# A change to a kernel

A Trainium2 kernel in Tile for eight cores. Each change is traced through the code before it is run; then its result is given, and at the end why.

## The inputs

From the reference program:

~~~python
kernel_name = 'mk_adaln_ffn_d1_seqx_r4_b4e9ee'
~~~

The reference program's inputs, by name, type and shape, before any split over the cores:

~~~text
x: bfloat16 [32, 64, 512]
cond_1024: bfloat16 [32, 256]
L0_cond_W3: bfloat16 [256, 512]
L0_cond_b3: bfloat16 [512]
L0_cond_W2: bfloat16 [512, 512]
L0_cond_b2: bfloat16 [512]
L0_ffn_W_fc: bfloat16 [2048, 512]
L0_ffn_W_proj: bfloat16 [512, 2048]
~~~

## The kernel

This version passes the check below.

~~~python
import concourse.bass as bass
import concourse.tile as tile
from concourse import mybir
from concourse.libnrt import PhysicalAddress, get_dma_mask_from_physical, logical_to_physical_core_id
from concourse.masks import make_identity
BF = mybir.dt.bfloat16
F32 = mybir.dt.float32
ALU = mybir.AluOpType
ACT = mybir.ActivationFunctionType
ENG = mybir.EngineType
ALL = ("core_a", "core_b", "hbm")
GROUPS = [list(range(8))]
PIECES = [(0, 0, 512), (1, 0, 256), (1, 256, 512)]
def chip_of(arm):
    me = arm.logical % 8
    phys = [logical_to_physical_core_id(arm.logical - me + r, arm.node_id_4, trn_type="TRN2") for r in range(8)]
    return me, [PhysicalAddress.from_phys(p) for p in phys]
def lowest(mask, n):
    got = 0
    while n:
        low = mask & -mask
        got, mask, n = got | low, mask ^ low, n - 1
    return got
def input_shard_spec():
    return {
        "x": (ALL, None, None),
        "cond_1024": (ALL, None),
        "L0_ffn_W_fc": (ALL, None),
        "L0_ffn_W_proj": (None, ALL),
    }
def kernel(tc, ins, outs):
    nc = tc.nc
    out = outs[0]
    x, cond = ins["x"], ins["cond_1024"]
    W3, b3, W2, b2 = (ins["L0_cond_" + k] for k in ("W3", "b3", "W2", "b2"))
    wfc, wpj = ins["L0_ffn_W_fc"], ins["L0_ffn_W_proj"]
    with tc.sbuf_pool(name="sb", bufs=1) as sb, tc.psum_pool(name="ps", bufs=8) as ps:
        mine = [sb.tile([128, 512], BF, name=f"mine{c}") for c in range(4)]
        every = [sb.tile([128, 8, 512], BF, name=f"every{c}") for c in range(4)]
        ot = [sb.tile([128, c1 - c0], BF, name=f"ot{i}") for i, (t, c0, c1) in enumerate(PIECES)]
        fin = [sb.tile([128, 8, c1 - c0], BF, name=f"fin{i}") for i, (t, c0, c1) in enumerate(PIECES)]
        wf = [sb.tile([128, 512], BF, name=f"wf{j}") for j in range(2)]
        wp = sb.tile([128, 4, 256], BF, name="wp")
        rows = sb.tile([16, 128], BF, name="rows")
        xt = sb.tile([128, 2, 512], BF, name="xt")
        W3t = sb.tile([128, 2, 512], BF, name="W3t")
        W2t = sb.tile([128, 4, 512], BF, name="W2t")
        ident = sb.tile([128, 128], BF, name="ident")
        make_identity(nc, ident[:])
        gmean = sb.tile([128, 128], BF, name="gmean")
        ones = sb.tile([128, 1], BF, name="ones")
        mix = sb.tile([128, 128], BF, name="mix")
        with tc.manual_schedule(engines={ENG.SP, ENG.Activation, ENG.DVE}):
            for j in range(2):
                nc.sync.dma_start(out=wf[j][:], in_=wfc[j * 128:(j + 1) * 128, :])
            nc.sync.dma_start(out=xt[:], in_=x.rearrange("b s d -> (b s) d").rearrange("(t p) d -> p t d", p=128))
            nc.scalar.dma_start(out=rows[0:8, :], in_=cond.rearrange("b (k p) -> (b k) p", p=128))
            nc.scalar.dma_start(out=rows[8:12, :], in_=b3.rearrange("(k p) -> k p", p=128))
            nc.scalar.dma_start(out=rows[12:16, :], in_=b2.rearrange("(k p) -> k p", p=128))
            nc.scalar.preload_act_table(ACT.Sqrt)
            nc.sync.dma_start(out=W3t[:], in_=W3.rearrange("(k p) d -> p k d", p=128))
            nc.sync.dma_start(out=W2t[:], in_=W2.rearrange("(k p) d -> p k d", p=128))
            nc.sync.dma_start(out=wp[:], in_=wpj.rearrange("(i p) h -> p i h", p=128))
            first = nc.sync.partition_id() == 0
            nc.vector.memset(gmean[:], 0.0)
            for a in range(2):
                nc.vector.memset(gmean[a * 64:(a + 1) * 64, a * 64:(a + 1) * 64], 1.0 / 128)
            nc.vector.memset(ones[:], 1.0)
            nc.vector.tensor_scalar(mix[:], ident[:], 64.0, None, op0=ALU.mult)
            for a in range(2):
                blk = mix[a * 64:(a + 1) * 64, a * 64:(a + 1) * 64]
                nc.vector.tensor_scalar(blk, blk, 1.0, None, op0=ALU.add)
        blocks = [[wf[j][:, k * 128:(k + 1) * 128] for k in range(4)] for j in range(2)]
        blocks += [[wp[:, i, k * 128:(k + 1) * 128] for i in range(4)] for k in range(2)]
        a2, sg, sc, m = ([sb.tile([128, 512], BF, name=f"{n}{c}") for c in range(4)] for n in ("a2", "sg", "sc", "m"))
        pt, pm = [None] * 4, [None] * 4
        def turn(c):
            pt[c] = ps.tile([128, 512], BF, name="pt", tag="work")
            for i, blk in enumerate(blocks[c]):
                nc.tensor.transpose(pt[c][:, i * 128:(i + 1) * 128], blk, ident[:])
            nc.scalar.activation(a2[c][:], pt[c][:], ACT.Abs, scale=2.0)
            nc.scalar.activation(sg[c][:], pt[c][:], ACT.Sign)
        def mean(c):
            pm[c] = ps.tile([128, 512], F32, name="pm", tag="work")
            nc.tensor.matmul(pm[c][:], lhsT=gmean[:], rhs=a2[c][:], start=True, stop=True)
        def ternary(c):
            nc.vector.tensor_scalar(sc[c][:], pm[c][:], 1e-8, None, op0=ALU.max)
            nc.vector.tensor_tensor(m[c][:], a2[c][:], sc[c][:], op=ALU.is_gt)
            nc.vector.tensor_tensor(m[c][:], m[c][:], sg[c][:], op=ALU.mult)
            nc.vector.tensor_tensor(mine[c][:], m[c][:], sc[c][:], op=ALU.mult)
        colT = sb.tile([128, 8], BF, name="colT")
        bias = sb.tile([128, 8], F32, name="bias")
        qe = sb.tile([128, 4, 4], F32, name="qe")
        xx = sb.tile([128, 4, 256], BF, name="xx")
        y = sb.tile([128, 4, 256], BF, name="y")
        h2 = sb.tile([128, 16, 256], BF, name="h2")
        sq = sb.tile([128, 16, 256], BF, name="sq")
        rs = sb.tile([128, 2], F32, name="rs")
        px, py = [None] * 4, [None] * 4
        with tc.collective(replica_groups=GROUPS, shared_outs=[e[:] for e in every + fin],
                           sems=4 + len(PIECES)) as cc:
            with tc.manual_schedule(engines={ENG.PE, ENG.Activation, ENG.DVE}):
                turn(0)
                mean(0)
                turn(1)
                ternary(0)
                mean(1)
                prow = ps.tile([128, 16], BF, name="prow", tag="work")
                nc.tensor.transpose(prow[:], rows[:], ident[0:16, 0:16])
                nc.vector.tensor_copy(colT[:], prow[:, 0:8])
                nc.vector.tensor_copy(bias[:], prow[:, 8:16])
                ternary(1)
                for dc in range(4):
                    px[dc] = ps.tile([128, 256], F32, name="px", tag="work")
                    for t in range(2):
                        nc.tensor.matmul(px[dc][:, t * 128:(t + 1) * 128], lhsT=xt[:, t, dc * 128:(dc + 1) * 128],
                                         rhs=mix[:], start=True, stop=True)
                pq = ps.tile([128, 4, 4], F32, name="pq", tag="work")
                cq = colT[:].rearrange("p (b k) -> p k b", k=2)
                for dc in range(4):
                    for k in range(2):
                        nc.tensor.matmul(pq[:, dc, :], lhsT=W3t[:, k, dc * 128:(dc + 1) * 128], rhs=cq[:, k, :],
                                         start=(k == 0), stop=(k == 1))
                    nc.scalar.activation(qe[:, dc, :], pq[:, dc, :], ACT.Relu, bias=bias[:, dc:dc + 1])
                    nc.vector.tensor_tensor(
                        xx[:, dc, :].rearrange("p (b s) -> p b s", s=64),
                        px[dc][:].rearrange("p (b s) -> p b s", s=64),
                        qe[:, dc, :].unsqueeze(2).to_broadcast([128, 4, 64]), op=ALU.mult)
                for dc in range(4):
                    for ec in range(4):
                        if dc == 0:
                            py[ec] = ps.tile([128, 256], F32, name="py", tag="work")
                        nc.tensor.matmul(py[ec][:], lhsT=W2t[:, dc, ec * 128:(ec + 1) * 128], rhs=xx[:, dc, :],
                                         start=(dc == 0), stop=(dc == 3))
                for ec in range(4):
                    nc.scalar.activation(y[:, ec, :], py[ec][:], ACT.Relu, bias=bias[:, 4 + ec:5 + ec])
                turn(2)
                mean(2)
                turn(3)
                ternary(2)
                mean(3)
                ternary(3)
                for c in range(4):
                    inc = cc.remote_dma_broadcast_einops(every[c][:], mine[c][:], remote_sem=cc.sems[c],
                                                         repeat="R p f -> S p R f")
                    cc.wait_inc(cc.sems[c], inc, acquire=[every[c][:]])
                for c in range(16):
                    ph = ps.tile([128, 256], F32, name="ph", tag="work")
                    for dk in range(4):
                        nc.tensor.matmul(ph[:], lhsT=every[c // 8][:, c % 8, dk * 128:(dk + 1) * 128], rhs=y[:, dk, :],
                                         start=(dk == 0), stop=(dk == 3))
                    r = sb.tile([128, 256], BF, name="r", tag="r", bufs=3)
                    nc.scalar.activation(r[:], ph[:], ACT.Relu)
                    nc.vector.tensor_tensor(h2[:, c, :], r[:], r[:], op=ALU.mult)
                    nc.vector.tensor_tensor(sq[:, c, :], h2[:, c, :], h2[:, c, :], op=ALU.mult)
                for i, (t, c0, c1) in enumerate(PIECES):
                    po = ps.tile([128, c1 - c0], F32, name="po", tag="work")
                    for c in range(16):
                        nc.tensor.matmul(po[:], lhsT=h2[:, c, t * 128:(t + 1) * 128],
                                         rhs=every[2 + c // 8][:, c % 8, c0:c1],
                                         start=(c == 0), stop=(c == 15))
                        if i == 0 and c == 12:
                            pss = ps.tile([128, 2], F32, name="pss", tag="work")
                            for u in range(2):
                                for e in range(16):
                                    nc.tensor.matmul(pss[:, u:u + 1], lhsT=sq[:, e, u * 128:(u + 1) * 128],
                                                     rhs=ones[:], start=(e == 0), stop=(e == 15))
                            nc.vector.tensor_scalar(rs[:], pss[:], 1.0 / 2048, 1.1920928955078125e-07,
                                                    op0=ALU.mult, op1=ALU.add)
                            nc.scalar.activation(rs[:], rs[:], ACT.Sqrt)
                            nc.vector.reciprocal(rs[:], rs[:])
                    nc.vector.scalar_tensor_tensor(out=ot[i][:], in0=po[:], scalar=rs[:, t:t + 1],
                                                   in1=xt[:, t, c0:c1], op0=ALU.mult, op1=ALU.add)
            ov = out.rearrange("b s d -> (b s) d").rearrange("(r t p) d -> p r t d", r=8, p=128)
            for i, (t, c0, c1) in enumerate(PIECES):
                for arm in tc.SwitchCoreId([ENG.Pool]):
                    me, cores = chip_of(arm)
                    if me:
                        cc.remote_dma(fin[i][:, me, :], ot[i][:], remote_sem=cc.sems[4 + i], pid=cores[0].pnc,
                                      routing_id=cores[0].rid,
                                      dma_engine_mask=lowest(get_dma_mask_from_physical(cores[me].phys, cores[0].phys), 8))
                    else:
                        cc.wait_inc(cc.sems[4 + i], 7 * 8, acquire=[fin[i][:]])
                nc.sync.dma_start(out=ov[:, 0, t, c0:c1], in_=ot[i][:])
                nc.sync.dma_start(out=ov[:, 1:, t, c0:c1], in_=fin[i][:, 1:, :], cond=first,
                                  bounds_check="skip_entire_dma")
~~~

## The check

Each version is built for the chip and then run in the instruction-level simulator with its race detector on. The run must end, and the outputs must be finite and agree with the reference within bounds. A version can fail by a data race, a semaphore race, a deadlock, NaN or inf, wrong values, a read of memory that it has not written, or a refusal by the build. The simulator fills memory that was never written with NaN and refuses most reads of bytes that still belong to an earlier tile. Tile gives a tile its slot at its first write; tiles of one tag take their slots in the order in which the code first writes them, while other ready work may be reordered; a deadlock over slots is found when the kernel is built. The race detector takes semaphore waits and drains, with what follows from them, as order. Queue order serves between TensorE's matmuls and transposes, except in the row-tile case below; on another engine it does not order a compute instruction's write after an earlier compute instruction's read, whatever the distance. It also counts as data races, when nothing orders them, two engines on one PSUM bank and 32-partition quadrant, reads included; two matmuls from different row tiles of one tiling mode into one bank and quadrant; and two Pool instructions in which different Q7 cores both read or both write the same 16 partitions, the cores being counted from each operand's start partition. A wait on an engine's compute instruction covers its earlier compute instructions. Most reads of SBUF or PSUM bytes last written under another tensor's name are refused, padding included.

## Change 1, to the kernel above

~~~diff
--- before.py
+++ after.py
@@ -10,7 +10,7 @@
 ENG = mybir.EngineType
 ALL = ("core_a", "core_b", "hbm")
 GROUPS = [list(range(8))]
-PIECES = [(0, 0, 512), (1, 0, 256), (1, 256, 512)]
+PIECES = [(0, 0, 512), (1, 0, 256), (1, 256, 384), (1, 384, 512)]
 def chip_of(arm):
     me = arm.logical % 8
     phys = [logical_to_physical_core_id(arm.logical - me + r, arm.node_id_4, trn_type="TRN2") for r in range(8)]
@@ -50,15 +50,16 @@
         gmean = sb.tile([128, 128], BF, name="gmean")
         ones = sb.tile([128, 1], BF, name="ones")
         mix = sb.tile([128, 128], BF, name="mix")
+        for dst, src in ((rows[0:8, :], cond.rearrange("b (k p) -> (b k) p", p=128)),
+                         (rows[8:12, :], b3.rearrange("(k p) -> k p", p=128)),
+                         (rows[12:16, :], b2.rearrange("(k p) -> k p", p=128))):
+            nc.gpsimd.dma_start(out=dst, in_=src)
         with tc.manual_schedule(engines={ENG.SP, ENG.Activation, ENG.DVE}):
-            for j in range(2):
-                nc.sync.dma_start(out=wf[j][:], in_=wfc[j * 128:(j + 1) * 128, :])
+            nc.scalar.preload_act_table(ACT.Sqrt)
+            nc.sync.dma_start(out=wf[0][:], in_=wfc[0:128, :])
             nc.sync.dma_start(out=xt[:], in_=x.rearrange("b s d -> (b s) d").rearrange("(t p) d -> p t d", p=128))
-            nc.scalar.dma_start(out=rows[0:8, :], in_=cond.rearrange("b (k p) -> (b k) p", p=128))
-            nc.scalar.dma_start(out=rows[8:12, :], in_=b3.rearrange("(k p) -> k p", p=128))
-            nc.scalar.dma_start(out=rows[12:16, :], in_=b2.rearrange("(k p) -> k p", p=128))
-            nc.scalar.preload_act_table(ACT.Sqrt)
             nc.sync.dma_start(out=W3t[:], in_=W3.rearrange("(k p) d -> p k d", p=128))
+            nc.sync.dma_start(out=wf[1][:], in_=wfc[128:256, :])
             nc.sync.dma_start(out=W2t[:], in_=W2.rearrange("(k p) d -> p k d", p=128))
             nc.sync.dma_start(out=wp[:], in_=wpj.rearrange("(i p) h -> p i h", p=128))
             first = nc.sync.partition_id() == 0
@@ -73,97 +74,138 @@
         blocks = [[wf[j][:, k * 128:(k + 1) * 128] for k in range(4)] for j in range(2)]
         blocks += [[wp[:, i, k * 128:(k + 1) * 128] for i in range(4)] for k in range(2)]
         a2, sg, sc, m = ([sb.tile([128, 512], BF, name=f"{n}{c}") for c in range(4)] for n in ("a2", "sg", "sc", "m"))
-        pt, pm = [None] * 4, [None] * 4
-        def turn(c):
-            pt[c] = ps.tile([128, 512], BF, name="pt", tag="work")
-            for i, blk in enumerate(blocks[c]):
-                nc.tensor.transpose(pt[c][:, i * 128:(i + 1) * 128], blk, ident[:])
-            nc.scalar.activation(a2[c][:], pt[c][:], ACT.Abs, scale=2.0)
-            nc.scalar.activation(sg[c][:], pt[c][:], ACT.Sign)
-        def mean(c):
-            pm[c] = ps.tile([128, 512], F32, name="pm", tag="work")
-            nc.tensor.matmul(pm[c][:], lhsT=gmean[:], rhs=a2[c][:], start=True, stop=True)
-        def ternary(c):
-            nc.vector.tensor_scalar(sc[c][:], pm[c][:], 1e-8, None, op0=ALU.max)
-            nc.vector.tensor_tensor(m[c][:], a2[c][:], sc[c][:], op=ALU.is_gt)
-            nc.vector.tensor_tensor(m[c][:], m[c][:], sg[c][:], op=ALU.mult)
-            nc.vector.tensor_tensor(mine[c][:], m[c][:], sc[c][:], op=ALU.mult)
         colT = sb.tile([128, 8], BF, name="colT")
         bias = sb.tile([128, 8], F32, name="bias")
         qe = sb.tile([128, 4, 4], F32, name="qe")
         xx = sb.tile([128, 4, 256], BF, name="xx")
         y = sb.tile([128, 4, 256], BF, name="y")
-        h2 = sb.tile([128, 16, 256], BF, name="h2")
-        sq = sb.tile([128, 16, 256], BF, name="sq")
+        r = [sb.tile([128, 256], BF, name=f"r{c}") for c in range(16)]
+        h2 = [sb.tile([128, 256], BF, name=f"h{c}") for c in range(16)]
+        sq = [sb.tile([128, 256], BF, name=f"sq{c}") for c in range(16)]
         rs = sb.tile([128, 2], F32, name="rs")
-        px, py = [None] * 4, [None] * 4
+        def bank(shape, dtype=F32):
+            return ps.tile(shape, dtype, name="bank", tag="bank")
+        pt, pm, px, py = [None] * 4, [None] * 4, [None] * 2, [None] * 4
+        pt[0], pm[0] = bank([128, 512], BF), bank([128, 512])
+        prow, pq = bank([128, 16], BF), bank([128, 4, 4])
+        pt[1], pm[1] = bank([128, 512], BF), bank([128, 512])
+        px = [bank([128, 2, 256]) for _ in range(2)]
+        def warm(p, n):
+            for _ in range(n):
+                nc.tensor.matmul(p[:, 0:128], lhsT=gmean[:], rhs=gmean[:], start=True, stop=True)
+        def turn(c):
+            for i, blk in enumerate(blocks[c]):
+                nc.tensor.transpose(pt[c][:, i * 128:(i + 1) * 128], blk, ident[:])
+        def absolute(c):
+            nc.scalar.activation(a2[c][:], pt[c][:], ACT.Abs, scale=2.0)
+        def sign(c):
+            nc.scalar.activation(sg[c][:], pt[c][:], ACT.Sign)
+        def mean(c):
+            nc.tensor.matmul(pm[c][:], lhsT=gmean[:], rhs=a2[c][:], start=True, stop=True)
+        def floor(c):
+            nc.vector.tensor_scalar(sc[c][:], pm[c][:], 1e-8, None, op0=ALU.max)
+        def ternary(c):
+            nc.vector.tensor_tensor(m[c][:], a2[c][:], sc[c][:], op=ALU.is_gt)
+            nc.vector.tensor_tensor(m[c][:], m[c][:], sg[c][:], op=ALU.mult)
+            nc.vector.tensor_tensor(mine[c][:], m[c][:], sc[c][:], op=ALU.mult)
         with tc.collective(replica_groups=GROUPS, shared_outs=[e[:] for e in every + fin],
                            sems=4 + len(PIECES)) as cc:
             with tc.manual_schedule(engines={ENG.PE, ENG.Activation, ENG.DVE}):
+                warm(pm[0], 17)
                 turn(0)
+                absolute(0)
+                sign(0)
+                warm(pm[0], 6)
+                for dc in range(4):
+                    for t in range(2):
+                        nc.tensor.matmul(px[dc // 2][:, dc % 2, t * 128:(t + 1) * 128],
+                                         lhsT=xt[:, t, dc * 128:(dc + 1) * 128], rhs=mix[:], start=True, stop=True)
                 mean(0)
-                turn(1)
-                ternary(0)
-                mean(1)
-                prow = ps.tile([128, 16], BF, name="prow", tag="work")
+                floor(0)
                 nc.tensor.transpose(prow[:], rows[:], ident[0:16, 0:16])
                 nc.vector.tensor_copy(colT[:], prow[:, 0:8])
                 nc.vector.tensor_copy(bias[:], prow[:, 8:16])
-                ternary(1)
-                for dc in range(4):
-                    px[dc] = ps.tile([128, 256], F32, name="px", tag="work")
-                    for t in range(2):
-                        nc.tensor.matmul(px[dc][:, t * 128:(t + 1) * 128], lhsT=xt[:, t, dc * 128:(dc + 1) * 128],
-                                         rhs=mix[:], start=True, stop=True)
-                pq = ps.tile([128, 4, 4], F32, name="pq", tag="work")
+                ternary(0)
+                turn(1)
+                absolute(1)
                 cq = colT[:].rearrange("p (b k) -> p k b", k=2)
                 for dc in range(4):
                     for k in range(2):
                         nc.tensor.matmul(pq[:, dc, :], lhsT=W3t[:, k, dc * 128:(dc + 1) * 128], rhs=cq[:, k, :],
                                          start=(k == 0), stop=(k == 1))
+                for dc in range(4):
                     nc.scalar.activation(qe[:, dc, :], pq[:, dc, :], ACT.Relu, bias=bias[:, dc:dc + 1])
                     nc.vector.tensor_tensor(
                         xx[:, dc, :].rearrange("p (b s) -> p b s", s=64),
-                        px[dc][:].rearrange("p (b s) -> p b s", s=64),
+                        px[dc // 2][:, dc % 2, :].rearrange("p (b s) -> p b s", s=64),
                         qe[:, dc, :].unsqueeze(2).to_broadcast([128, 4, 64]), op=ALU.mult)
+                sign(1)
+                mean(1)
+                floor(1)
+                ternary(1)
                 for dc in range(4):
                     for ec in range(4):
                         if dc == 0:
-                            py[ec] = ps.tile([128, 256], F32, name="py", tag="work")
+                            py[ec] = bank([128, 256])
                         nc.tensor.matmul(py[ec][:], lhsT=W2t[:, dc, ec * 128:(ec + 1) * 128], rhs=xx[:, dc, :],
                                          start=(dc == 0), stop=(dc == 3))
                 for ec in range(4):
                     nc.scalar.activation(y[:, ec, :], py[ec][:], ACT.Relu, bias=bias[:, 4 + ec:5 + ec])
+                pt[2], pm[2], pt[3], pm[3] = bank([128, 512], BF), bank([128, 512]), bank([128, 512], BF), bank([128, 512])
                 turn(2)
+                turn(3)
+                absolute(2)
+                sign(2)
                 mean(2)
-                turn(3)
+                floor(2)
                 ternary(2)
-                mean(3)
-                ternary(3)
                 for c in range(4):
                     inc = cc.remote_dma_broadcast_einops(every[c][:], mine[c][:], remote_sem=cc.sems[c],
                                                          repeat="R p f -> S p R f")
                     cc.wait_inc(cc.sems[c], inc, acquire=[every[c][:]])
-                for c in range(16):
-                    ph = ps.tile([128, 256], F32, name="ph", tag="work")
+                def fc(c):
+                    ph = bank([128, 256])
                     for dk in range(4):
                         nc.tensor.matmul(ph[:], lhsT=every[c // 8][:, c % 8, dk * 128:(dk + 1) * 128], rhs=y[:, dk, :],
                                          start=(dk == 0), stop=(dk == 3))
-                    r = sb.tile([128, 256], BF, name="r", tag="r", bufs=3)
-                    nc.scalar.activation(r[:], ph[:], ACT.Relu)
-                    nc.vector.tensor_tensor(h2[:, c, :], r[:], r[:], op=ALU.mult)
-                    nc.vector.tensor_tensor(sq[:, c, :], h2[:, c, :], h2[:, c, :], op=ALU.mult)
+                    nc.scalar.activation(r[c][:], ph[:], ACT.Relu)
+                def square(c):
+                    nc.vector.tensor_tensor(h2[c][:], r[c][:], r[c][:], op=ALU.mult)
+                def fourth(c, act):
+                    if act:
+                        nc.scalar.activation(sq[c][:], h2[c][:], ACT.Square)
+                    else:
+                        nc.vector.tensor_tensor(sq[c][:], h2[c][:], h2[c][:], op=ALU.mult)
+                fc(0)
+                fc(1)
+                absolute(3)
+                sign(3)
+                mean(3)
+                floor(3)
+                ternary(3)
+                for c in range(2, 16):
+                    fc(c)
+                    square(c - 2)
+                    if c >= 9:
+                        fourth(2 * (c - 9), False)
+                        fourth(2 * (c - 9) + 1, True) if 2 * (c - 9) + 1 < c - 3 else None
+                square(14)
+                square(15)
+                done = {2 * (c - 9) for c in range(9, 16)} | {2 * (c - 9) + 1 for c in range(9, 16) if 2 * (c - 9) + 1 < c - 3}
+                for c in range(16):
+                    if c not in done:
+                        fourth(c, c % 2 == 1)
                 for i, (t, c0, c1) in enumerate(PIECES):
-                    po = ps.tile([128, c1 - c0], F32, name="po", tag="work")
+                    po = bank([128, c1 - c0])
                     for c in range(16):
-                        nc.tensor.matmul(po[:], lhsT=h2[:, c, t * 128:(t + 1) * 128],
+                        nc.tensor.matmul(po[:], lhsT=h2[c][:, t * 128:(t + 1) * 128],
                                          rhs=every[2 + c // 8][:, c % 8, c0:c1],
                                          start=(c == 0), stop=(c == 15))
                         if i == 0 and c == 12:
-                            pss = ps.tile([128, 2], F32, name="pss", tag="work")
+                            pss = bank([128, 2])
                             for u in range(2):
                                 for e in range(16):
-                                    nc.tensor.matmul(pss[:, u:u + 1], lhsT=sq[:, e, u * 128:(u + 1) * 128],
+                                    nc.tensor.matmul(pss[:, u:u + 1], lhsT=sq[e][:, u * 128:(u + 1) * 128],
                                                      rhs=ones[:], start=(e == 0), stop=(e == 15))
                             nc.vector.tensor_scalar(rs[:], pss[:], 1.0 / 2048, 1.1920928955078125e-07,
                                                     op0=ALU.mult, op1=ALU.add)
@@ -181,6 +223,6 @@
                                       dma_engine_mask=lowest(get_dma_mask_from_physical(cores[me].phys, cores[0].phys), 8))
                     else:
                         cc.wait_inc(cc.sems[4 + i], 7 * 8, acquire=[fin[i][:]])
-                nc.sync.dma_start(out=ov[:, 0, t, c0:c1], in_=ot[i][:])
+                nc.scalar.dma_start(out=ov[:, 0, t, c0:c1], in_=ot[i][:])
                 nc.sync.dma_start(out=ov[:, 1:, t, c0:c1], in_=fin[i][:, 1:, :], cond=first,
                                   bounds_check="skip_entire_dma")
~~~

### Trace

1. The diff, hunk by hunk.
 - `PIECES`: four entries instead of three; piece 1 keeps columns 0:256, and 256:512 is cut into two widths of 128. This touches `ot`, `fin`, `po` and `sems=4 + len(PIECES)`.
 - Loads: the three `rows` DMAs move to gpsimd, the table preload moves to the front, and `wf[1]` loads after `W3t`.
 - Buffers: `r`, `h2`, `sq` become 16 separate [128, 256] tiles each. All PSUM tiles go through `bank(...)` under one tag `bank`, with 8 slots.
 - Helpers: `turn` is split into `turn`, `absolute`, `sign`; `ternary` is split into `floor`, `ternary`; `warm` is new.
 - Body: matmuls and stages are reordered, and chunk 3's work moves past the broadcast loop, after `fc(1)`. `fourth` may run on ScalarE.
 - Tail: the local output store moves from the sync to the scalar queue.

2. Pieces. `ot` widths are 512, 256, 128, 128, and `fin` uses 8 × 1024 × 2 = 16384 bytes per partition, as before. `cc.sems[4 + i]` for i = 0..3 gives indices 4..7, and `sems` is 8. Each wait is `7 * 8`, from seven senders. The column ranges cover t = 1 once. Closed by `sems=4 + len(PIECES)`.

3. Loads. `rows[0:8]`, `[8:12]`, `[12:16]` fill all 16 partitions before `nc.tensor.transpose(prow[:], rows[:], ident[0:16, 0:16])`. The DMAs have no cast, and the Trainium skill's DMA page allows plain DMAs from GpSimd. `wf[0]` and `wf[1]` together cover rows 0:256 of `wfc`. Nothing is left unwritten here.

4. PSUM slots. Do eight `bank` slots suffice in first-write order? The order is `pm[0]` (through `warm(pm[0], 17)`), `pt[0]`, `px[0]`, `px[1]`, `prow`, `pt[1]`, `pq`, `pm[1]`: eight tiles. The ninth is `py[0]`, and by then the last readers precede it in code: `sign(0)`, `floor(0)`, the two `prow` copies, the `qe` activations, the `xx` multiplies, `sign(1)`, `floor(1)`. Four `py` take four slots, then `pt[2]`, `pt[3]`, `pm[2]` take three more. `py` is freed by the `y` activations. `ph` for `fc(0)` and `fc(1)` and then `pm[3]` find slots, since `pt[2]` and `pm[2]` end at `sign(2)` and `floor(2)`. No slot waits on a later reader.

5. Accumulation. `warm` writes `pm[0][:, 0:128]` with start and stop, and `mean(0)` later overwrites the whole bank with `start=True`. `px[dc // 2]` is [128, 2, 256] fp32, exactly 2048 bytes, one bank; its four single-matmul groups sit at disjoint columns and do not accumulate across each other. A later `start=True` clears bits, not data, per the Trainium skill's PSUM page. `pq` groups run k = 0, 1 in full before the next dc. `pss` has its own bank inside the open `po` group. These close.

6. Chunks 0 and 1. `absolute(0)` writes `a2[0]`, `mean(0)` reads it, `floor(0)` writes `sc[0]`, `ternary(0)` writes `mine[0]`. Chunk 1 runs `turn(1)`, `absolute(1)`, `sign(1)`, `mean(1)`, `floor(1)`, `ternary(1)`. Each producer is written before its reader.

7. Chunks 2 and 3 against the broadcast. After `y` the code has `turn(2)`, `turn(3)`, `absolute(2)`, `sign(2)`, `mean(2)`, `floor(2)`, `ternary(2)`. Then comes the unchanged loop: `for c in range(4):` with `cc.remote_dma_broadcast_einops(every[c][:], mine[c][:], remote_sem=cc.sems[c], ...)`. Trips 0, 1, 2 read `mine[0]`, `mine[1]`, `mine[2]`, all written above.
 Trip 3 reads `mine[3]`. Who writes it? Only `nc.vector.tensor_tensor(mine[c][:], m[c][:], sc[c][:], op=ALU.mult)` in `ternary(3)`, and the calls `absolute(3)`, `sign(3)`, `mean(3)`, `floor(3)`, `ternary(3)` stand after `fc(1)`, below the loop.

8. Could dependency tracking still put `ternary(3)` first? Dependencies follow the traced order: the broadcast's read of `mine[3]` comes first, the write second, so the edge is write-after-read and holds `ternary(3)` back until the broadcast has read. `mine[3]` has `bufs=1`, its own name, and no earlier write of any kind. Python's `def fc` does not defer the loop: the loop runs immediately when it is reached. In the old code `ternary(3)` stood before the loop, so that order was what made the read valid. The source of broadcast 3 is therefore a tile that has not even a slot, as a slot comes with the first write. This is followed to failure: a read of memory never written, on every core and every schedule.

9. What form does it take? A tile read before its first write has no producer and no slot, so the read itself is the fault. Were it let through, `every[3]` would hold NaN fill and the last `po` groups (c = 8..15 use `every[2 + c // 8]`, that is `every[3]`) would turn NaN. The unwritten read precedes that.

10. The fc loop. c = 2 squares `r[0]`; c = 9 squares 7 and does `fourth(0)`, `fourth(1)` since 1 < 6; c = 13 does 8 and 9 since 9 < 10; c = 14 does 10 only, as 11 < 11 is false; c = 15 squares 13 and does 12. `done` is the even values 0..12 plus 1, 3, 5, 7, 9; the rest, 11, 13, 14, 15, follow `square(15)`. Every `sq` is written once, after its `h2`, and before the `pss` matmuls. No fault.

11. Tail. `nc.scalar.dma_start` of `ot[i]` is an HWDGE store with no cast, into row block 0, while the sync store writes `ov[:, 1:, ...]`; the two are disjoint. SBUF growth is about 6.5 KiB for `r`, and the large buffers come nowhere near the 208 KiB limit.

12. Weighing. One fault was found, certain on every schedule: the fourth broadcast reads `mine[3]` before anything writes it. It comes before any NaN in an output, which would be its consequence. The forecast is an unwritten read, with NaN as the runner-up.

Verdict before the run: it reads memory that it has not written, or goes out of bounds (chance of passing: 3 in 100).

### Result

The version read memory that it had not written, or went out of bounds.

~~~text
concourse.bass_interp.WorkerFailure: Worker process crashed during simulation: 2 (exit code 1), 4 (exit code 1), 8 (exit code 1)
Worker 2 raised RuntimeError: Attempt to read data for sbuf tensor mine3_103 (id: 9) accessed memory that's uninitialized
(The other workers' errors are in this exception's `raised`, and on stderr.)
~~~

## Trying a fix

Step 7 found this fault. The message's sbuf tensor mine3_103 is mine[3], read by broadcast trip 3 before ternary(3). The worker numbers select no data path. Send 3 has to be traced after ternary(3); moving only that send keeps chunk 3's compute behind fc(1), as the change intends.

~~~diff
--- before.py
+++ after.py
@@ -160,8 +160,10 @@
                 floor(2)
                 ternary(2)
-                for c in range(4):
+                def send(c):
                     inc = cc.remote_dma_broadcast_einops(every[c][:], mine[c][:], remote_sem=cc.sems[c],
                                                          repeat="R p f -> S p R f")
                     cc.wait_inc(cc.sems[c], inc, acquire=[every[c][:]])
+                for c in range(3):
+                    send(c)
                 def fc(c):
                     ph = bank([128, 256])
@@ -184,4 +186,5 @@
                 floor(3)
                 ternary(3)
+                send(3)
                 for c in range(2, 16):
                     fc(c)
~~~

Sends 0 to 2 follow their ternaries, and send(3) now follows the write of mine[3], before any po matmul reads every[3]. Each semaphore keeps one send and one announced count. fc(0) and fc(1) need only every[0], whose send comes earlier, so no cycle between cores arises. Buffer space and the order of bank first writes stay as they were. The remaining risk is a second fault in the warm matmuls or the tail that the early read hid. Chance of passing: 87 in 100.

The patched version passed the check.

The pass confirms that `send(3)` below `ternary(3)` gives the fourth broadcast written data; it was not run on a chip. This cures the fault and gives up nothing of the reordering. The forecast's "`fc(0)` and `fc(1)` need only every[0]" holds among the broadcast buffers alone, for both also read `y`, written earlier. Moving chunk 3's five later stages back above the loop would also put the write first (not run), at the price of that part of the change.

## Why change 1 failed

A send's source must be written earlier in traced order; the rule comes from the code and the run. In the passing kernel the same loop stood after `ternary(3)`, which protected it. With `repeat=` the broadcast is a push, so it reads this core's own `mine[3]`. A chip would be harmed too (not run): stale SBUF bytes would reach `every[3]`, the right operand of the `po` matmuls for c = 8 to 15.

The trace in hindsight. Step 7 decided it, by asking who writes `mine[3]`, and step 8 turned it into an unwritten read. Step 8's words "a tile that has not even a slot", repeated in step 9 as "no producer and no slot", hold only up to the write in `ternary(3)`, with which the slot comes: the build finished and the simulator read a placed tensor. Only a write ahead of the read was missing. Step 1's "chunk 3's work moves past the broadcast loop" is too wide: `turn(3)` stays above the loop, and only its five later stages move, so the try's "chunk 3's compute behind fc(1)" also means those five alone. Step 9's "last `po` groups" is also wrong: c = 8 to 15 is the second half of every `po` group, so NaN in `every[3]` would reach all four pieces. The other counts hold on recounting: eight first-written banks before `py[0]`, leftovers 11, 13, 14, 15 in step 10, 6.5 KiB growth in step 11. The result settles that the build does not refuse such a read. The patched version's pass, with those other lines unchanged, agrees with the closures of steps 2 to 6, 10 and 11 under the check; no chip run shows them.

To carry over. When a change moves a stage such as `ternary(3)` below a loop that already sends every chunk, check for each trip of the loop that its source, here `mine[c]`, is written above it.
